# A change to a kernel

A Trainium2 kernel in Tile. Each change is traced through the code before it is run; then its result is given, and at the end why.

## The reference

~~~python
import numpy as np
import jax
import jax.numpy as jnp
def _softmax(x, axis=-1):
    return jax.nn.softmax(x, axis=axis)
def _gelu(x):
    return jax.nn.gelu(x, approximate=True)
def _silu(x):
    return jax.nn.silu(x)
def _sigmoid(x):
    return jax.nn.sigmoid(x)
def _layernorm(x, axis=-1, eps=1e-5):
    m = jnp.mean(x, axis=axis, keepdims=True)
    v = jnp.var(x, axis=axis, keepdims=True)
    return (x - m) / jnp.sqrt(v + eps)
def _scatter_add(tgt, idx, src, axis=0):
    return tgt.at[idx].add(src)
def _segment_sum(src, seg, n):
    return jax.ops.segment_sum(src, seg, n)
kernel_name = 'mk_adj_resnorm_d2_adj_512_ea45e1'
def setup_inputs(seed: int = 0):
    np.random.seed(seed)
    _w = jnp.asarray
    def _rec_inputs():
        import jax
        import jax.numpy as jnp
        _gk = jax.random.key(seed)
        x = -0.0005207 + 1.001 * jax.random.normal(jax.random.fold_in(_gk, 1), (3327, 512), jnp.float32)
        _a = jax.random.bernoulli(jax.random.fold_in(_gk, 2), 0.00120228, (3327, 3327))
        _a = jnp.logical_or(_a, jnp.swapaxes(_a, -1, -2))
        _a = jnp.logical_or(_a, jnp.eye(3327, dtype=bool))
        _af = _a.astype(jnp.float32)
        adj = _af
        return x, adj
    x, adj = _rec_inputs()
    def _L0_gnn_setup():
        import jax, jax.numpy as jnp
        import numpy as np
        N, F, H, FO = (4096, 512, 4, 128)
        NEG_INF = -10000000000.0
        LRELU_ALPHA = 0.2
        key = jax.random.key(seed)
        k_x, k_a, k_w, k_as, k_an = jax.random.split(key, 5)
        X = jax.random.normal(k_x, (N, F), dtype=jnp.float32)
        A = (jax.random.uniform(k_a, (N, N)) < 0.01).astype(jnp.float32)
        A = jnp.minimum(A + jnp.eye(N, dtype=jnp.float32), 1.0)
        W = jax.random.normal(k_w, (H, F, FO), dtype=jnp.float32) * 0.05
        b = jnp.zeros((H, FO), dtype=jnp.float32)
        a_self = jax.random.normal(k_as, (H, FO), dtype=jnp.float32) * 0.05
        a_neigh = jax.random.normal(k_an, (H, FO), dtype=jnp.float32) * 0.05
        return {'X': X, 'A': A, 'W': W, 'b': b, 'a_self': a_self, 'a_neigh': a_neigh}
    _L0_gnn_all = _L0_gnn_setup()
    _L0_gnn_in = {k: v for k, v in _L0_gnn_all.items() if k in ('W', 'b', 'a_self', 'a_neigh', )}
    del _L0_gnn_all
    def _L1_gnn_setup():
        import jax, jax.numpy as jnp
        import numpy as np
        N = 6144
        D_IN = 512
        D_OUT = 512
        DENSITY = 0.005
        key = jax.random.key(seed)
        ks = jax.random.split(key, 12)
        x = jax.random.normal(ks[0], (N, D_IN), dtype=jnp.float32)
        adj_a = (jax.random.uniform(ks[1], (N, N)) < DENSITY).astype(jnp.float32)
        adj_b = (jax.random.uniform(ks[2], (N, N)) < DENSITY).astype(jnp.float32)
        W_sa = jax.random.normal(ks[3], (D_IN, D_OUT), dtype=jnp.float32) * (1.414 / np.sqrt(D_IN + D_OUT))
        a_sa = jax.random.normal(ks[4], (1, 2 * D_OUT), dtype=jnp.float32) * (1.414 / np.sqrt(1 + 2 * D_OUT))
        stdv = 1.0 / np.sqrt(D_OUT)
        W_gcnb = jax.random.uniform(ks[5], (D_IN, D_OUT), minval=-stdv, maxval=stdv, dtype=jnp.float32)
        b_gcnb = jax.random.uniform(ks[6], (D_OUT,), minval=-stdv, maxval=stdv, dtype=jnp.float32)
        s = 1.0 / np.sqrt(2 * D_IN)
        Wa = jax.random.uniform(ks[7], (1, 2 * D_IN), minval=-s, maxval=s, dtype=jnp.float32)
        ba = jax.random.uniform(ks[8], (1,), minval=-s, maxval=s, dtype=jnp.float32)
        Wb = jax.random.uniform(ks[9], (1, 2 * D_IN), minval=-s, maxval=s, dtype=jnp.float32)
        bb = jax.random.uniform(ks[10], (1,), minval=-s, maxval=s, dtype=jnp.float32)
        return {'x': x, 'adj_a': adj_a, 'adj_b': adj_b, 'W_sa': W_sa, 'a_sa': a_sa, 'W_gcnb': W_gcnb, 'b_gcnb': b_gcnb, 'Wa': Wa, 'ba': ba, 'Wb': Wb, 'bb': bb}
    _L1_gnn_all = _L1_gnn_setup()
    _L1_gnn_in = {k: v for k, v in _L1_gnn_all.items() if k in ('W_sa', 'a_sa', 'W_gcnb', 'b_gcnb', 'Wa', 'ba', 'Wb', 'bb', )}
    del _L1_gnn_all
    return {
        "x": x,
        "adj": adj,
        "L0_gnn_W": _L0_gnn_in["W"],
        "L0_gnn_b": _L0_gnn_in["b"],
        "L0_gnn_a_self": _L0_gnn_in["a_self"],
        "L0_gnn_a_neigh": _L0_gnn_in["a_neigh"],
        "L1_gnn_W_sa": _L1_gnn_in["W_sa"],
        "L1_gnn_a_sa": _L1_gnn_in["a_sa"],
        "L1_gnn_W_gcnb": _L1_gnn_in["W_gcnb"],
        "L1_gnn_b_gcnb": _L1_gnn_in["b_gcnb"],
        "L1_gnn_Wa": _L1_gnn_in["Wa"],
        "L1_gnn_ba": _L1_gnn_in["ba"],
        "L1_gnn_Wb": _L1_gnn_in["Wb"],
        "L1_gnn_bb": _L1_gnn_in["bb"],
    }
def reference(x, adj, L0_gnn_W, L0_gnn_b, L0_gnn_a_self, L0_gnn_a_neigh, L1_gnn_W_sa, L1_gnn_a_sa, L1_gnn_W_gcnb, L1_gnn_b_gcnb, L1_gnn_Wa, L1_gnn_ba, L1_gnn_Wb, L1_gnn_bb):
    import jax
    import jax.numpy as jnp
    def _L0_gnn_ref(X, A, W, b, a_self, a_neigh):
        import jax, jax.numpy as jnp
        import numpy as np
        N, F, H, FO = (4096, 512, 4, 128)
        NEG_INF = -10000000000.0
        LRELU_ALPHA = 0.2
        feats = jnp.einsum('nf,hfo->hno', X, W)
        e_s = jnp.einsum('hno,ho->hn', feats, a_self)
        e_n = jnp.einsum('hno,ho->hn', feats, a_neigh)
        logits = e_s[:, :, None] + e_n[:, None, :]
        logits = jnp.where(logits > 0, logits, LRELU_ALPHA * logits)
        logits = logits + NEG_INF * (1.0 - A)[None, :, :]
        attn = jax.nn.softmax(logits, axis=-1)
        out = jnp.einsum('hnm,hmo->hno', attn, feats)
        out = out + b[:, None, :]
        out = jnp.transpose(out, (1, 0, 2)).reshape(X.shape[0], -1)
        return jax.nn.relu(out)
    def _L1_gnn_ref(x, adj_a, adj_b, W_sa, a_sa, W_gcnb, b_gcnb, Wa, ba, Wb, bb):
        import jax, jax.numpy as jnp
        import numpy as np
        N = 6144
        D_IN = 512
        D_OUT = 512
        DENSITY = 0.005
        type_sum_a = adj_a @ x
        type_sum_b = adj_b @ x
        attn_a = jax.nn.sigmoid(jnp.concatenate([type_sum_a, x], axis=1) @ Wa.T + ba)
        attn_b = jax.nn.sigmoid(jnp.concatenate([type_sum_b, x], axis=1) @ Wb.T + bb)
        h = x @ W_sa
        Hd = h.shape[1]
        s_left = h @ a_sa[0, :Hd]
        s_right = h @ a_sa[0, Hd:]
        scores = s_left[:, None] + s_right[None, :]
        e = jnp.where(adj_a != 0, jnp.exp(-jax.nn.leaky_relu(scores, 0.01)), 0.0)
        attn = e / (jnp.sum(e, axis=1, keepdims=True) + 1e-05)
        x_a = attn @ h
        x_b = adj_b @ (x @ W_gcnb) + b_gcnb
        return jax.nn.sigmoid(attn_a * x_a + attn_b * x_b)
    x = _layernorm(x + _L0_gnn_ref(x, adj, L0_gnn_W, L0_gnn_b, L0_gnn_a_self, L0_gnn_a_neigh), axis=-1)
    x = _layernorm(x + _L1_gnn_ref(x, adj, adj, L1_gnn_W_sa, L1_gnn_a_sa, L1_gnn_W_gcnb, L1_gnn_b_gcnb, L1_gnn_Wa, L1_gnn_ba, L1_gnn_Wb, L1_gnn_bb), axis=-1)
    return x
~~~

## The kernel

This version passes the check below. Parts that the changes do not touch are left out, as marked.

~~~python
from contextlib import ExitStack
import concourse.bass as bass
import concourse.tile as tile
from concourse import mybir
from concourse.masks import make_identity
from concourse._compat import with_exitstack
F32 = mybir.dt.float32
AF = mybir.ActivationFunctionType
ALU = mybir.AluOpType
AX = mybir.AxisListType
PSUM = bass.MemoryType.PSUM
P = 128
LN_EPS = 1e-5
I32 = mybir.dt.int32
BF16 = mybir.dt.bfloat16
BIG = 1e30
NEG = 1e10
NG = (12, 14)
S = 24
CAPS = (14, 12, 11, 10, 9, 9, 8, 8, 7, 6, 6, 5) + (14, 13, 11, 10, 10, 9, 9, 8, 8, 7, 7, 6, 5, 4)
STAIRS = (50, 30, 18, 11, 7, 5, 3, 2, 1, 1)
LW = 32
ND = 25
# ... lines 24 to 28 left out
GRP = 4
CH = 512
# ... lines 31 to 77 left out
):
    nc = tc.nc
    N, F = out.shape
    NP = x.shape[0]
    H, FO = a_self.shape
    KT = F // P
    NT = NP // P
    assert len(CAPS) == NT == sum(NG) and NP == N + 1
    HC = F // 2 + H
    ROW = F + 2 * H
    chunks = list(range(0, NP, CH))
    T0 = (0, NG[0])
    B = len(STAIRS)
    C0 = CAPS[0]
    assert sum(STAIRS) == P and C0 == CAPS[NG[0]] and C0 + B == S
    ctx.enter_context(tc.manual_schedule())
    const = ctx.enter_context(tc.tile_pool(name="const", bufs=1))
    dram = ctx.enter_context(tc.tile_pool(name="dram", bufs=1, space=bass.MemoryType.DRAM))
    table0 = dram.tile([NP, ROW], F32, name="table0")
# ... lines 97 to 122 left out
    no_step = const.tile([P, B], F32, name="no_step")
# ... lines 124 to 130 left out
    def row1(j):
        g, i = place(j)
        return x1[g][:, i, :]
    def slots(j):
        return S + 1 if j in T0 else CAPS[j] + 1
    p0 = tc.alloc_tile_pool(name="p0", bufs=1, side="right")
    psl = tc.alloc_tile_pool(name="psl", bufs=1, space=PSUM, side="right")
    pj = tc.alloc_tile_pool(name="pj", bufs=1, side="left")
    psf = tc.alloc_tile_pool(name="psf", bufs=2, space=PSUM, side="left")
    w0 = pj.tile([P, KT, 2, HC], F32, name="w0")
    nc.sync.dma_start(w0, W0)
    a_rows = []
    for s, a in enumerate((a_neigh, a_self)):
        a_row = pj.tile([P, F], F32, name=f"a_row{s}")
# ... lines 145 to 147 left out
    def load_x(i):
        if i < len(chunks):
            cw = min(CH, NP - chunks[i])
            xc = xcs[i] = pj.tile([P, KT, CH], F32, tag="xc", name=f"xc{i}", bufs=3)
            nc.sync.dma_start(xc[:, :, :cw], xB[i] if cw == CH else xL)
    halves = halves_of(NT)
    loaded = {}
    def load_adj(i):
        cw = min(CH, NP - chunks[i])
        for q, (a, b) in enumerate(pairs_of(NT)):
            at = p0.tile([P, 2, CH], F32, tag="at", name=f"at{i}_{a}", bufs=AT)
            nc.sync.dma_start(at[:, :, :cw], adjB[i, q] if cw == CH else adjL[q])
# ... lines 160 to 162 left out
    wsa0 = pj.tile([P, KT, F], F32, name="wsa0")
    nc.scalar.dma_start(wsa0, W_sa.rearrange("(k p) o -> p k o", p=P))
    asa_rows = []
    for s in range(2):
        a_row = pj.tile([P, F], F32, name=f"asa_row{s}")
# ... lines 168 to 175 left out
    pow2 = p0.tile([P, 4, 32], BF16, name="pow2")
    nc.gpsimd.memset(pow2, 0.0)
    pq = p0.tile([P, 8], I32, name="pq")
    nc.gpsimd.iota(pq, pattern=[[-16, 8]], base=0, channel_multiplier=1)
    inside = p0.tile([P, 8], F32, name="inside")
    nc.vector.tensor_scalar(inside, pq, 0, None, ALU.is_ge)
    upto = p0.tile([P, 8], F32, name="upto")
    nc.vector.tensor_scalar(upto, pq, 15, None, ALU.is_le)
    nc.vector.tensor_mul(inside, inside, upto)
    nc.vector.tensor_scalar(inside, inside, 256.0, None, ALU.mult)
# ... lines 186 to 189 left out
    less1 = p0.tile([P, P], BF16, name="less1")
    nc.vector.tensor_scalar(less1, ident, -1.0, None, ALU.mult)
    blk = p0.tile([P, 2], F32, name="blk")
    nc.gpsimd.iota(
        blk, pattern=[[P, 2]], base=0, channel_multiplier=1, allow_small_or_imprecise_dtypes=True
    )
    NM = max(NG)
    degs = p0.tile([P, ND, NM], F32, name="degs")
    nc.gpsimd.iota(
        degs, pattern=[[-1, ND], [0, NM]], base=ND - 1, channel_multiplier=0,
        allow_small_or_imprecise_dtypes=True,
    )
    before = p0.tile([P, P], F32, name="before")
    nc.gpsimd.memset(before, 1.0)
    nc.gpsimd.affine_select(
        before, before, pattern=[[1, P]], compare_op=ALU.is_gt, fill=0.0, base=0, channel_multiplier=-1
    )
    all1 = p0.tile([P, ND * NM], F32, name="all1")
    nc.gpsimd.memset(all1, 1.0)
    st = p0.tile([P, NT, LW], I32, name="st")
    nc.gpsimd.memset(st, 0)
    nc.gpsimd.iota(st[:, :, 0], pattern=[[P, NT]], base=0, channel_multiplier=1)
    for g, n in enumerate(NG):
        nc.gpsimd.iota(st[:, T0[g] : T0[g] + n, S + 1], pattern=[[P, n]], base=0, channel_multiplier=1)
    for s in range(2):
        for hh in range(2):
            prod = pj.tile([P, KT, 2, FO], F32, tag="prod", name=f"prod{s}_{hh}", bufs=4)
            (nc.vector, nc.gpsimd)[s].tensor_mul(
                prod,
                w0[:, :, hh, 0 : 2 * FO].rearrange("p k (h o) -> p k h o", h=2),
                a_rows[s][:, hh * 2 * FO : (hh + 1) * 2 * FO]
                .rearrange("p (k h o) -> p k h o", k=1, h=2)
                .to_broadcast([P, KT, 2, FO]),
            )
            nc.vector.tensor_reduce(w0[:, :, s, 2 * FO + 2 * hh : 2 * FO + 2 * hh + 2], prod, AX.X, ALU.add)
    zrow = pj.tile([1, ROW], F32, name="zrow")
# ... lines 226 to 234 stand in the diff
            for s in range(2):
                src = w[0:1, s * F : (s + 1) * F].rearrange("o (k p) -> p (o k)", p=P)
                nc.gpsimd.dma_start(v1[:, :, 3 * s + 1 + i], src)
    nc.gpsimd.dma_start(bias0, row_bcast(b0, F))
    nc.gpsimd.dma_start(bias_g, row_bcast(b_g, F))
    nc.gpsimd.dma_start(selves, diag)
    nc.gpsimd.memset(bias8, 0.0)
    nc.gpsimd.dma_start(bias8[:, 4:5], row_bcast(ba, 1))
    nc.gpsimd.dma_start(bias8[:, 5:6], row_bcast(bb, 1))
    for s in range(2):
        for k in range(KT):
            prod = pj.tile([P, F], F32, tag="prod1", name=f"sprod{s}_{k}", bufs=2)
# ... lines 247 to 250 left out
    in_step = p0.tile([P, P], F32, name="in_step")
    nc.gpsimd.memset(in_step, 1.0)
    nc.gpsimd.memset(no_step, 0.0)
    for b, n in enumerate(STAIRS):
        o = sum(STAIRS[:b])
        nc.gpsimd.tensor_copy(to_row[:, o : o + n], ident[:, :n])
        nc.gpsimd.affine_select(
            in_step[:, o : o + n], in_step[:, o : o + n], pattern=[[0, n]], compare_op=ALU.is_equal, fill=0.0,
            base=-b, channel_multiplier=1,
        )
        nc.gpsimd.affine_select(
            no_step[:, b : b + 1], no_step[:, b : b + 1], pattern=[[0, 1]], compare_op=ALU.is_ge, fill=-BIG,
            base=n - 1, channel_multiplier=-1,
        )
    deg = [p0.tile([P, n], F32, name=f"deg{i}") for i, n in enumerate(NG)]
    def features(t):
        i = t * P // CH
        xc = xcs[i]
        o = t * P - chunks[i]
        pf = psf.tile([P, 2, 512], F32, tag="pf", name=f"pf{t}")
        for k, hh in ((k, hh) for hh in range(2) for k in range(KT)):
            nc.tensor.matmul(
                pf[:, hh, :HC], xc[:, k, o : o + P], w0[:, k, hh, :], start=(k == 0), stop=(k == KT - 1)
# ... lines 274 to 284 stand in the diff
        t0 = chunks[i] // P
        return (t0, min(CH, NP - chunks[i]) // P, *place(t0))
    def make_codes(i):
        own0, nt = span(i)[:2]
        v = vs[i] = p0.tile([P, 2, CH], F32, tag="v", name=f"v{i}", bufs=2)
        for half, ms in enumerate(halves):
            pc = psl.tile([P, CH], F32, tag=f"pc{half}", name=f"pc{half}_{i}")
# ... lines 292 to 303 left out
            nc.scalar.activation(
                v[:w, half, : nt * P], pc[:w, : nt * P], AF.Identity, bias=blk[:w, half : half + 1]
            )
    def turn_codes(i):
        for j in range(span(i)[1]):
            if j % 2 == 0:
                two = psl.tile([P, 2, 2 * P], F32, tag="pv", name=f"pv{i}_{j}", bufs=2)
# ... lines 311 to 315 left out
    def top_codes(i):
        ent = ents[i] = p0.tile([P, 4, S], F32, tag="ent", name=f"ent{i}", bufs=2)
        for j in range(span(i)[1]):
            top8(nc, p0, ent[:, j, :], pvs[i, j][:, : P + widths[1]], P + widths[1], "v", f"{i}_{j}")
    def decode(i):
        _, nt, _, _ = span(i)
        ent = ents[i]
        bn = p0.tile([P, 4, S], I32, tag="bn", name=f"bn{i}")
        nc.vector.tensor_copy(bn[:, :nt], ent[:, :nt])
        nc.vector.tensor_scalar(bn[:, :nt], bn[:, :nt], 255, None, ALU.bitwise_and)
        code = codes_left[i] = p0.tile([P, 4, S], F32, tag="code", name=f"code{i}")
        nc.vector.tensor_sub(code[:, :nt], ent[:, :nt], bn[:, :nt])
        cand = cands[i] = p0.tile([P, 4, LEVELS, S], F32, tag="cand", name=f"cand{i}")
        bit = p0.tile([P, 4, S], F32, tag="bit", name=f"bit{i}")
        for lv in range(LEVELS):
            nc.vector.tensor_scalar(
                bit[:, :nt].bitcast(I32), code[:, :nt].bitcast(I32), 0x7F800000, None, ALU.bitwise_and
# ... lines 333 to 335 left out
    def pick(i):
# ... lines 337 to 339 left out
        key = p0.tile([P, 4, S], F32, tag="key", name=f"key{i}")
        for j in range(nt):
            top8(nc, p0, key[:, j, :], cands[i][:, j].rearrange("p l s -> p (l s)"), LEVELS * S, "c", t0 + j)
        nc.vector.tensor_scalar(ovf[:, t0 : t0 + nt, 2], key[:, :nt, S - 1], -255.0, None, ALU.add)
        some = p0.tile([P, 4, S], F32, tag="some", name=f"some{i}")
        nc.vector.tensor_scalar(some[:, :nt], key[:, :nt], 255.5, None, ALU.is_gt)
        nc.vector.tensor_reduce(deg[g][:, l0 : l0 + nt], some[:, :nt], AX.X, ALU.add)
        low = p0.tile([P, 4, S], I32, tag="low", name=f"low{i}")
        nc.vector.tensor_copy(low[:, :nt], key[:, :nt])
        nc.vector.tensor_scalar(low[:, :nt], low[:, :nt], 255, 4, ALU.bitwise_and, ALU.logical_shift_left)
        nc.vector.tensor_scalar(
            key[:, :nt].bitcast(I32), key[:, :nt].bitcast(I32), 23, None, ALU.logical_shift_right
        )
        nc.vector.tensor_add(low[:, :nt], low[:, :nt], key[:, :nt].bitcast(I32))
        nc.vector.scalar_tensor_tensor(
            some[:, :nt], low[:, :nt], float(-135 - N), some[:, :nt], ALU.add, ALU.mult
        )
        nc.vector.tensor_scalar(st[:, t0 : t0 + nt, 1 : S + 1], some[:, :nt], float(N), None, ALU.add)
    hot = {}
    def rank_a(g):
        n = NG[g]
        oh = p0.tile([P, ND * NM], F32, tag="oh", name=f"oh{g}")[:, : ND * n]
# ... lines 362 to 366 left out
    def rank_b(g):
# ... lines 368 to 370 left out
        tot = psl.tile([P, CH], F32, tag="pc0", name=f"tot{g}")
        nc.tensor.matmul(tot[:, :w], ones, oh, start=True, stop=True)
        pre = psl.tile([P, CH], F32, tag="pc1", name=f"pre{g}")
        nc.tensor.matmul(pre[:, :w], before, oh, start=True, stop=True)
        tots = p0.tile([P, ND * NM], F32, tag="tots", name=f"tots{g}")[:, :w]
        nc.vector.tensor_copy(tots, tot[:, :w])
        cum = p0.tile([P, ND * NM], F32, tag="cum", name=f"cum{g}")[:, :w]
        nc.vector.tensor_tensor_scan(cum, all1[:, :w], tots, 0.0, ALU.mult, ALU.add)
# ... lines 379 to 381 left out
        rk = p0.tile([P, NM], F32, tag="rk", name=f"rk{g}")
        nc.vector.tensor_reduce(rk[:, :n], cum.rearrange("p (v t) -> p t v", v=ND), AX.X, ALU.add)
        ranki = p0.tile([P, NM], I32, tag="ranki", name=f"ranki{g}", bufs=2)
# ... lines 385 to 397 left out
    def own_x(j):
        nc.gpsimd.indirect_dma_start(
            out=row1(j)[:, 0:F], out_offset=None, in_=x, in_offset=bass.IndirectOffsetOnAxis(ap=own(j), axis=0)
        )
    def covered():
        for g, n in enumerate(NG):
            past = over[:, T0[g] : T0[g] + n, :]
            nc.vector.scalar_tensor_tensor(past, srt[g][:, :, 1 : S + 1], N, past, ALU.is_lt, ALU.mult)
        bad = m0.tile([P, 4], F32, name="bad")
# ... lines 407 to 412 left out
        pb = psx.tile([P, B * H], F32, tag="pcol", name="pbad", bufs=2)
        nc.tensor.matmul(pb[:, 0:1], ones, bad[:, 3:4], start=True, stop=True)
        nc.vector.tensor_copy(flag, pb[0:1, 0:1])
    ts = iter(range(NT))
    def more(n):
        for _ in range(n):
            t = next(ts, None)
            if t is not None:
                features(t)
                later(3)
    def stairs_ready():
        both = psl.tile([P, 2, 2 * P], F32, tag="pv", name="stairs", bufs=2)
# ... lines 425 to 427 left out
        nc.vector.tensor_copy(step_of, both[:, 1, :B])
    def climb(g, pool, psum):
        of = pool.tile([P, B + H], F32, tag="of", name=f"of{g}")
        nc.vector.tensor_copy(of[:, :B], srt[g][:, 0, C0 + 1 : S + 1])
        nc.vector.tensor_copy(of[:, B:], srt[g][:, 0, S + 2 : S + 2 + H].bitcast(F32))
        nc.tensor.matmul(psum, to_row, of, start=True, stop=True)
        nc.vector.tensor_mul(of[:, :B], psum[:, :B], step_of)
        id_ = pool.tile([P, 1], F32, tag="id_", name=f"id_{g}")
        nc.vector.tensor_reduce(id_, of[:, :B], AX.X, ALU.add)
        nc.vector.tensor_copy(ids2[g], id_)
        nc.vector.tensor_copy(es2[g], psum[:, B:])
    NC0 = NG[0] * P // CH
    assert NG[0] * P % CH == 0
# ... lines 441 to 443 left out
    for i in range(len(chunks)):
        make_codes(i)
        more(1)
        if i == NC0:
            rankis[0] = rank_b(0)
            sort(0, rankis[0], nc.gpsimd)
        turn_codes(i)
        top_codes(i)
        decode(i)
# ... lines 453 to 464 stand in the diff
    pj.release()
    gp = ctx.enter_context(tc.tile_pool(name="gp", bufs=1))
    m0 = ctx.enter_context(tc.tile_pool(name="m0", bufs=2))
    ps = ctx.enter_context(tc.tile_pool(name="ps", bufs=1, space=PSUM))
    def gather(table, j):
        g, i = place(j)
        ahead = 0 if table is table1 else 1 + g
        c = CAPS[j] + ahead
# ... lines 473 to 476 left out
        for q0 in range(0, c + more, w):
            m = min(w, c - q0)
            buf = gp.tile([P, U, ROW], F32, tag="g", name=f"g_{nc.next_id()}", bufs=GB)
# ... lines 480 to 504 left out
    def to_nodes(pool, psum, name, cols):
        n = cols.shape[1]
        spread = pool.tile([P, B, n], F32, tag=f"spread{n}", name=f"spread_{name}")
        nc.vector.tensor_tensor(
            spread, step_of.rearrange("p (b o) -> p b o", o=1).to_broadcast([P, B, n]),
            cols.rearrange("p (o n) -> p o n", o=1).to_broadcast([P, B, n]), ALU.mult,
        )
        out = psum[:, : B * n]
        nc.tensor.matmul(out, to_node, spread.rearrange("p b n -> p (b n)"), start=True, stop=True)
        return out.rearrange("p (b n) -> p b n", b=B)
    def to_rows(pool, psum, name, weights):
        n = weights.shape[2]
        out = psum[:, : B * n]
        nc.tensor.matmul(out, to_row, weights.rearrange("p b n -> p (b n)"), start=True, stop=True)
        own_step = pool.tile([P, B, n], F32, tag=f"own_step{n}", name=f"own_step_{name}")
        nc.vector.tensor_tensor(
            own_step, out.rearrange("p (b n) -> p b n", b=B),
            step_of.rearrange("p (b o) -> p b o", o=1).to_broadcast([P, B, n]), ALU.mult,
        )
# ... lines 524 to 560 stand in the diff
    got, ws, accs, ws2 = {}, {}, {}, {}
    def weigh_a(j):
        c = slots(j)
        g, i = place(j)
        w = ws[j] = m0.tile([P, S + 1, H], F32, tag="w", name=f"w{j}", bufs=3)
        es = srt[g][:, i : i + 1, S + 2 : S + 2 + H].bitcast(F32)
        for s0, n, buf, o in got[j]:
            nc.vector.tensor_add(w[:, s0 : s0 + n, :], buf[:, o : o + n, F : F + H], es.to_broadcast([P, n, H]))
        if j in T0:
            logit = m0.tile([P, H], F32, tag="logit", name=f"logit{j}")
            nc.vector.tensor_add(logit, stair[j][:, F : F + H], es2[g])
            small = psx.tile([P, B * H], F32, tag="pcol", name=f"to_nodes{j}", bufs=2)
            nc.vector.tensor_tensor(
                w[:, C0 + 1 :, :], to_nodes(m0, small, f"n{j}", logit),
                no_step.rearrange("p (b o) -> p b o", o=1).to_broadcast([P, B, H]), ALU.add,
            )
        nc.vector.scalar_tensor_tensor(w[:, :c], w[:, :c], 0.2, w[:, :c], ALU.mult, ALU.max)
        mx = m0.tile([P, 1, H], F32, tag="mx", name=f"mx{j}")
# ... lines 579 to 581 left out
    def weigh_b(j):
        c, w = slots(j), ws[j]
        den = m0.tile([P, 1, H], F32, tag="den", name=f"den{j}")
# ... lines 585 to 587 left out
        if j in T0:
            small = psx.tile([P, B * H], F32, tag="pcol", name=f"to_rows{j}", bufs=2)
            ws2[j] = to_rows(m0, small, f"n{j}", w[:, C0 + 1 :, :])
    def attend(j):
        w = ws[j]
        acc = accs[j] = ps.tile([P, F], F32, tag="acc", name=f"acc{j}", bufs=2)
        nc.tensor.matmul(acc, ident, bias0, start=True, stop=False)
        for s0, n, buf, o in got[j]:
            for s in range(s0, s0 + n):
                gv = buf[:, o + s - s0, 0:F].rearrange("p (h o) -> p h o", h=H)
                if s % 3 == 2:
                    for h in range(H):
                        nc.scalar.activation(gv[:, h, :], gv[:, h, :], AF.Copy, scale=w[:, s, h : h + 1])
                else:
                    nc.vector.tensor_tensor(
                        gv, gv, w[:, s, :].rearrange("p (h o) -> p h o", o=1).to_broadcast([P, H, FO]), ALU.mult
                    )
                nc.tensor.matmul(
                    acc, ident, buf[:, o + s - s0, 0:F], start=False, stop=(s == CAPS[j] and j not in T0)
                )
        if j in T0:
            gv = stair[j][:, 0:F].rearrange("p (h o) -> p h o", h=H)
            nc.vector.tensor_tensor(
                gv, gv, ws2[j].rearrange("p (h o) -> p h o", o=1).to_broadcast([P, H, FO]), ALU.mult
            )
            nc.tensor.matmul(acc, to_node, stair[j][:, 0:F], start=False, stop=True)
    turned = {}
    def columns1(j):
# ... lines 616 to 624 stand in the diff
        turned[j] = pcol
    def columns3(j):
        nc.vector.tensor_copy(row1(j)[:, F : F + NCOL], turned[j])
    def publish(j, scale, shift):
        row = row1(j)[:, 0:F]
        nc.scalar.activation(row, row, AF.Identity, scale=scale, bias=shift)
        col = row1(j)[:, F : F + NCOL]
        t = m0.tile([P, NCOL], F32, tag="shifted", name=f"shifted{j}")
        nc.vector.scalar_tensor_tensor(t, v1sum, shift, bias8, ALU.mult, ALU.add)
        nc.vector.scalar_tensor_tensor(col, col, scale, t, ALU.mult, ALU.add)
        scatter("table1", table1[:, :], own(j), row1(j), N - 1)
    AHEAD = 3
    for i in range(AHEAD):
        got[order0[i]] = gather(table0, order0[i])
    sort(1, rankis[1], nc.sync)
    later(len(tasks))
    psl.release()
    p0.release()
    x1b = ctx.enter_context(tc.tile_pool(name="x1b", bufs=1, side="right"))
    x1[1] = x1b.tile([P, NG[1], ROW], F32, name="x1b")
    over = x1b.tile([P, NT, S], F32, name="over")
    psx = tc.alloc_tile_pool(name="psx", bufs=1, space=PSUM, side="right")
    psum = psx.tile([P, B * H], F32, tag="pcol", name="pv1sum", bufs=2)[:, :NCOL]
    for k in range(KT):
        nc.tensor.matmul(psum, ones, v1[:, k, :], start=(k == 0), stop=(k == KT - 1))
    nc.vector.tensor_copy(v1sum, psum)
# ... lines 651 to 657 stand in the diff
            got[j] = gather(table0, j)
# ... lines 659 to 680 stand in the diff
            climb(1, m0, psx.tile([P, B * H], F32, tag="pcol", name="climb1", bufs=2)[:, : B + H])
        if i == NG[0]:
            nc.vector.memset(over, 0.0)
            for j, c in enumerate(CAPS):
                if j in T0:
                    nc.vector.tensor_scalar(over[:, j, c:S], no_step, 0.0, None, ALU.is_lt)
                else:
                    nc.vector.memset(over[:, j, c:S], 1.0)
        if i + 1 < NT:
            weigh_a(order0[i + 1])
            weigh_b(order0[i + 1])
# ... lines 692 to 694 left out
    m1 = ctx.enter_context(tc.tile_pool(name="m1", bufs=2))
    ps1 = ctx.enter_context(tc.tile_pool(name="ps1", bufs=1, space=PSUM, side="right"))
# ... lines 697 to 700 left out
    by_len = sorted(range(NT), key=lambda j: CAPS[j])
    order, last, mid = by_len[:6], by_len[6:7], by_len[7:]
    half = len(mid) // 2
    short, long = mid[:half], mid[half:][::-1]
    long = [long[k] for k in (2, 0, 3, 1)] + long[4:]
    while short or long:
        order += long[:1] + short[:1]
        short, long = short[1:], long[1:]
    order += last
    ew, gates, sums, plain, proj, zs, stair_sum = {}, {}, {}, {}, {}, {}, {}
    def weights_a(j):
# ... lines 712 to 725 stand in the diff
        for i, (s0, n, g, _) in enumerate(got[j]):
            nc.vector.tensor_reduce(
                gate[:, 4 + 2 * i : 6 + 2 * i], g[:, :n, F + 1 : F + 3].rearrange("p s i -> p i s"), AX.X, ALU.add
            )
        parts = len(got[j])
        if j in T0:
            nc.vector.tensor_reduce(
                gate[:, 4 + 2 * parts : 6 + 2 * parts], cols[:, :, 1:3].rearrange("p b i -> p i b"), AX.X, ALU.add
            )
            parts += 1
        nc.vector.tensor_add(gate[:, 0:2], gate[:, 4:6], row1(j)[:, F + 4 : F + 6])
        for i in range(1, parts):
            nc.vector.tensor_add(gate[:, 0:2], gate[:, 0:2], gate[:, 4 + 2 * i : 6 + 2 * i])
        nc.scalar.activation(gate[:, 0:2], gate[:, 0:2], AF.Tanh, scale=0.5)
    def weights_b(j):
        c, e, gate = slots(j), ew[j], gates[j]
        nc.vector.tensor_scalar(gate[:, 2:3], gate[:, 2:3], 1e-5, None, ALU.add)
        nc.vector.tensor_scalar(gate[:, 0:2], gate[:, 0:2], 0.5, 0.5, ALU.mult, ALU.add)
        nc.vector.reciprocal(gate[:, 2:3], gate[:, 2:3])
        nc.vector.tensor_scalar(e[:, :c], e[:, :c], gate[:, 2:3], gate[:, 0:1], ALU.mult, ALU.mult)
        if j in T0:
# ... lines 747 to 753 stand in the diff
                if left:
                    got_.add(s0 + i)
                    left -= 1
        return got_
    def scaled_first(j):
        sw = sums[j] = m1.tile([P, F], F32, tag="sw", name=f"sw{j}")
        nc.scalar.activation(sw, row1(j)[:, 0:F], AF.Copy, scale=ew[j][:, 0:1])
        if j in T0:
            scaled = m1.tile([P, F], F32, tag="scaled", name=f"scaled{j}", bufs=1)
            nc.scalar.activation(scaled, stair[j][:, 0:F], AF.Copy, scale=ws2[j])
            stair_sum[j] = ps1.tile([P, F], F32, tag="stair", name=f"stair_sum{j}")
            nc.tensor.matmul(stair_sum[j], to_node, scaled, start=True, stop=True)
    def weighted(j, part):
        e, sw, two = ew[j], sums[j], paired(j)
        cut = max(two) + 2
        for s0, n, g, _ in got[j]:
            for i in range(n):
                s = s0 + i
                if (s < cut) != (part == 0):
                    continue
                nc.vector.scalar_tensor_tensor(sw, g[:, i, 0:F], e[:, s : s + 1], sw, ALU.mult, ALU.add)
# ... lines 775 to 778 left out
    def plain_sum(j, sums_of_two):
        two = paired(j)
        single, double = [(ident, row1(j)[:, 0:F])], []
        for s0, n, g, _ in got[j]:
            for i in range(n):
                if s0 + i - 1 in two:
                    double.append((ident, g[:, i, 0:F]))
                elif s0 + i not in two:
# ... lines 787 to 792 left out
        for i, (to, row) in enumerate(rows):
            nc.tensor.matmul(
                plain[j], to, row, start=(not sums_of_two and i == 0),
                stop=(sums_of_two and i == len(rows) - 1),
            )
    def turn(j, half):
        src = sums[j] if half == 0 else zs[j, "sp"]
        pt = (ps, ps1)[half].tile([P, KT, P], F32, tag="pt", name=f"pt{half}_{j}")
        for k in range(KT):
            nc.tensor.transpose(pt[:, k, :], src[:, k * P : (k + 1) * P], ident)
        sT = zs[j, half] = m1.tile([P, KT, P], F32, tag=f"sT{half}", name=f"sT{half}_{j}")
        nc.scalar.copy(sT, pt)
    def project(j, half):
        sT, wt = zs[j, half], (wsa, wg)[half]
        if half == 0:
            proj[j] = ps1.tile([P, F], F32, tag="po", name=f"po{j}", bufs=2)
# ... lines 809 to 822 stand in the diff
            got[at_(i + 3)] = gather(table1, at_(i + 3))
        if jp is not None:
            sp = zs[jp, "sp"] = m1.tile([P, F], F32, tag="sp", name=f"sp{jp}")
            nc.scalar.activation(sp, plain[jp], AF.Copy, scale=gates[jp][:, 1:2])
            turn(jp, 0)
            turn(jp, 1)
        if j is not None:
            plain_sum(j, False)
            weighted(j, 0)
        if jpp is not None:
# ... lines 833 to 838 stand in the diff
            plain_sum(j, True)
            weighted(j, 1)
        if jp is not None:
            project(jp, 1)
        if j1 is not None:
            weights_a(j1)
        if ready:
            k0, scale, shift = ready
            for k in range(k0, i - 2):
                z = zs[order[k]]
                nc.scalar.activation(
                    z, z, AF.Identity, scale=scale[:, k - k0 : k - k0 + 1], bias=shift[:, k - k0 : k - k0 + 1]
                )
                scatter("out", out, own(order[k]), z, N - 1)
# ... lines 853 to 864 stand in the diff
    tc: tile.TileContext,
    x: bass.AP,
    xT: bass.AP,
    adj: bass.AP,
    adjT: bass.AP,
    W0: bass.AP,
    b0: bass.AP,
# ... lines 872 to 882 left out
):
    nc = tc.nc
    N, F = x.shape
    H, _, FO = W0.shape
    KT = F // P
    NT = (N + P - 1) // P
    NFULL = N // P
    def rows(t):
        return min(P, N - t * P)
    def load_adjT(dst, t0, g, n0, nw):
# ... lines 893 to 897 left out
        else:
            assert g == 1
            load_rows(nc, dst[:, 0, :nw], adjT[t0 * P : N, n0 : n0 + nw], N - t0 * P)
    def groups(g):
        full = [(t, min(g, NFULL - t)) for t in range(0, NFULL, g)]
        return full + ([(NFULL, 1)] if NFULL < NT else [])
    const = ctx.enter_context(tc.tile_pool(name="const", bufs=1))
# ... lines 905 to 909 left out
    nc.vector.memset(eps, LN_EPS)
    nbig = const.tile([P, 1], F32, name="nbig")
    nc.vector.memset(nbig, -BIG)
# ... lines 913 to 919 left out
    ecol = const.tile([P, NT, 2 * H], F32, name="ecol")
    nc.vector.memset(ecol, 0.0)
    en02 = const.tile([P, NT, H], F32, name="en02")
    rcol = const.tile([P, NT, 2, H], F32, name="rcol")
    x1_pool = ctx.enter_context(tc.tile_pool(name="x1", bufs=1))
    x1 = x1_pool.tile([P, NT, F], F32, name="x1")
    def transpose_bcast(dst, col, nr):
        nc.tensor.transpose(dst, col.to_broadcast([nr, P]), ident[:nr, :nr])
    def normalise(pool, t0, tiles, stats):
# ... lines 929 to 933 left out
        for j, t in enumerate(tiles):
            if nr < P:
                nc.scalar.activation(rstd[: rows(t), j : j + 1], stats[: rows(t), j, 1:2], AF.Sqrt, bias=eps[: rows(t)])
        if nr == P:
            nc.scalar.activation(rstd[:, :nt], stats[:, :nt, 1], AF.Sqrt, bias=eps)
        nc.vector.reciprocal(rstd[:, :nt], rstd[:, :nt])
        for j, t in enumerate(tiles):
            r = rows(t)
            nc.vector.tensor_scalar(
                x1[:r, t, :], x1[:r, t, :], stats[:r, j, 0:1], rstd[:r, j : j + 1], ALU.subtract, ALU.mult
            )
    with tc.tile_pool(name="feats", bufs=1) as feats_pool:
        feats = feats_pool.tile([P, NT, F], F32, name="feats")
        with tc.tile_pool(name="p0", bufs=1) as p0, tc.tile_pool(name="p0s", bufs=2) as p0s, tc.tile_pool(
            name="p0ps", bufs=2, space=PSUM
        ) as ps0:
            w0 = p0.tile([P, KT, H, FO], F32, name="w0")
            for h in range(H):
                nc.sync.dma_start(w0[:, :, h, :], W0[h].rearrange("(k p) o -> p k o", p=P))
            v0 = p0.tile([P, KT, 2 * H], F32, name="v0")
            for s, a in enumerate((a_self, a_neigh)):
                a_row = p0s.tile([P, F], F32, tag="a_row", name=f"a_row{s}")
                nc.sync.dma_start(a_row, row_bcast(a, F))
                for k in range(KT):
                    prod = p0s.tile([P, H, FO], F32, tag="prod", name=f"prod{s}_{k}")
# ... lines 959 to 961 left out
            CH = 2 * P
            for c0 in range(0, N, CH):
# ... lines 964 to 966 left out
                for t in range(c0 // P, (c0 + cw + P - 1) // P):
                    r, o = rows(t), t * P - c0
                    pe = ps0.tile([P, 2 * H], F32, tag="pe", name=f"pe{t}")
                    pf = ps0.tile([P, F], F32, tag="pf", name=f"pf{t}")
# ... lines 971 to 985 left out
            MC = (N + NC3 - 1) // NC3
            for t in range(NT):
                r = rows(t)
                for c in range(NC3):
                    m0, mw = c * MC, min(MC, N - c * MC)
# ... lines 991 to 1008 left out
        NB, G = 512, 4
        with tc.tile_pool(name="m0", bufs=2) as m0p, tc.tile_pool(name="m0o", bufs=1, space=PSUM) as pso, tc.tile_pool(
            name="m0t", bufs=2, space=PSUM
        ) as pst:
            for n0 in range(0, N, NB):
                nw = min(NB, N - n0)
                tiles = list(range(n0 // P, (n0 + nw + P - 1) // P))
                rr = m0p.tile([P, 2, H, NB], F32, tag="rr", name=f"rr{n0}")
                for j, t in enumerate(tiles):
                    r = rows(t)
                    for s in range(2):
                        pt = pst.tile([P, H, P], F32, tag="pt", name=f"prr{t}_{s}")
# ... lines 1021 to 1025 left out
                for t0, g in groups(G):
# ... lines 1027 to 1030 left out
                    for t in range(t0, t0 + g):
# ... lines 1032 to 1046 left out
                        first, last = t == 0, t == NT - 1
# ... lines 1048 to 1061 left out
                stats = m0p.tile([P, 4, 2], F32, tag="stats", name=f"stats{n0}")
                for j, t in enumerate(tiles):
# ... lines 1064 to 1066 left out
                    pt = pst.tile([P, H, P], F32, tag="pt", name=f"po_t{t}")
# ... lines 1068 to 1079 left out
                    st6 = m0p.tile([P, 6], F32, tag="st6", name=f"st6_{t}")
# ... lines 1081 to 1091 left out
    with tc.tile_pool(name="p1", bufs=1) as p1, tc.tile_pool(name="p1s", bufs=2) as p1s, tc.tile_pool(
        name="p1ps", bufs=2, space=PSUM
    ) as ps1:
# ... lines 1095 to 1111 left out
        for t in range(NT):
            r = rows(t)
            pt = ps1.tile([P, KT, P], F32, tag="pt", name=f"x1t{t}")
            for k in range(KT):
                nc.tensor.transpose(pt[:, k, :r], x1[:r, t, k * P : (k + 1) * P], ident[:r, :r])
            xt1 = p1s.tile([P, KT, P], F32, tag="xt1", name=f"xt1_{t}")
# ... lines 1118 to 1121 left out
            for k in range(KT):
                first, last = k == 0, k == KT - 1
# ... lines 1124 to 1134 left out
    NB = NJ * P
    with tc.tile_pool(name="m1", bufs=2) as m1p, tc.tile_pool(name="m1o", bufs=1, space=PSUM) as pso, tc.tile_pool(
        name="m1t", bufs=2, space=PSUM
    ) as pst:
        for n0 in range(0, N, NB):
# ... lines 1140 to 1142 left out
            for j, t in enumerate(tiles):
                r = rows(t)
                pt = pst.tile([P, 2, P], F32, tag="pt", name=f"psr{t}")
# ... lines 1146 to 1152 left out
            for t0, g in groups(G):
                at = m1p.tile([P, G, NB], F32, tag="at", name=f"at{n0}_{t0}")
                load_adjT(at, t0, g, n0, nw)
                for t in range(t0, t0 + g):
# ... lines 1157 to 1166 left out
                    first, last = t == 0, t == NT - 1
# ... lines 1168 to 1178 left out
            stats = m1p.tile([P, 4, 2], F32, tag="stats", name=f"stats1_{n0}")
            for j, t in enumerate(tiles):
                r = rows(t)
                pd = pst.tile([P, 3], F32, tag="pt", name=f"pd1_{t}")
# ... lines 1183 to 1194 left out
                za = m1p.tile([P, F], F32, tag="za", name=f"za{t}")
# ... lines 1196 to 1202 left out
                st6 = m1p.tile([P, 6], F32, tag="st6", name=f"st6b_{t}")
# ... lines 1204 to 1209 left out
def gat_then_gated_gnn(tc, x, xT, xB, xL, adj, adjT, adjB, adjL, diag, xo, W0, W0B, b0, a_self, a_neigh, *rest):
    N = adj.shape[0]
    with tc.tile_pool(name="flag", bufs=1) as pool:
# ... lines 1213 to 1216 left out
def laid_out(x, adj, W0):
    import numpy as np
    F = x.shape[1]
    pad = -x.shape[0] % P
    xp = np.pad(x, [(0, pad), (0, 0)])
    NP = xp.shape[0]
    full = NP // CH * CH
# ... lines 1224 to 1226 left out
    H, _, FO = W0.shape
# ... lines 1228 to 1255 left out
def kernel(**inputs):
# ... lines 1257 to 1262 left out
    arrays, args = {}, {}
    for name, a in laid.items():
        a = np.ascontiguousarray(a)
        arrays[f"in_{name}"] = a
        args[name] = nc.dram_tensor(f"in_{name}", a.shape, mybir.dt.from_np(a.dtype), kind="ExternalInput").ap()
# ... lines 1268 to 1272 left out
~~~

## The check

Each version is built for the chip and then run in the instruction-level simulator with its race detector on. The run must end, and the outputs must be finite and agree with the reference within bounds. A version can fail by a data race, a semaphore race, a deadlock, NaN or inf, wrong values, a read of memory that it has not written, or a refusal by the build. The simulator fills memory that was never written with NaN and refuses most reads of bytes that still belong to an earlier tile. Tile gives a tile its slot at its first write; tiles of one tag take their slots in the order in which the code first writes them, while other ready work may be reordered; a deadlock over slots is found when the kernel is built.

## Change 1, to the kernel above

~~~diff
--- before.py
+++ after.py
@@ -226,9 +226,11 @@
     nc.gpsimd.memset(zrow, 0.0)
     nc.gpsimd.memset(zrow[:, F : F + 1], BIG)
     nc.gpsimd.dma_start(table1[N:NP, :], zrow)
-    nrow = pj.tile([1, ROW], F32, name="nrow")
-    nc.gpsimd.memset(nrow, 0.0)
-    nc.gpsimd.memset(nrow[:, F : F + H], -BIG)
+    pad = p0.tile([P, 1], F32, name="pad")
+    nc.gpsimd.memset(pad, 0.0)
+    nc.gpsimd.affine_select(
+        pad, pad, pattern=[[0, 1]], compare_op=ALU.is_ge, fill=-BIG, base=P - 2, channel_multiplier=-1
+    )
     nc.gpsimd.memset(v1, 0.0)
     with nc.allow_non_contiguous_dma(reason="four vectors of 512, onto partitions"):
         for i, w in enumerate((Wa, Wb)):
@@ -274,11 +276,12 @@
             )
         row = pj.tile([P, ROW], F32, tag="row", name=f"row{t}", bufs=4)
         nc.scalar.copy(row[:, 0:F].rearrange("p (h o) -> p h o", h=2), pf[:, :, 0 : F // 2])
-        nc.scalar.copy(row[:, F:ROW].rearrange("p (h o) -> p h o", h=2), pf[:, :, F // 2 : HC])
+        nc.scalar.activation(
+            row[:, F:ROW].rearrange("p (h o) -> p h o", h=2), pf[:, :, F // 2 : HC], AF.Identity,
+            bias=pad if t == NT - 1 else 0.0,
+        )
         nc.scalar.copy(st[:, t, S + 2 : S + 2 + H].bitcast(F32), pf[:, 1, F // 2 : HC])
         nc.gpsimd.dma_start(table0[t * P : (t + 1) * P, :], row)
-        if t == NT - 1:
-            nc.gpsimd.dma_start(table0[N:NP, F : F + H], nrow[:, F : F + H])
     widths = [32 * ((len(ms) + 3) // 4) for ms in halves]
     vs, pvs, ents, cands, codes_left = {}, {}, {}, {}, {}
     def span(i):
@@ -453,12 +456,11 @@
         pick(i)
         if i == NC0 - 1:
             rank_a(0)
-        if i == NC0 + 1:
-            climb(0, p0, psl.tile([P, CH], F32, tag="pc1", name="climb0")[:, : B + H])
         more(4)
     later(len(tasks))
     nc.sync.dma_start(own1[:, 0, :], xo)
     nc.sync.dma_start(own1[:, 1, :], table0[NG[0] * P : NP, :])
+    climb(0, p0, psl.tile([P, CH], F32, tag="pc1", name="climb0")[:, : B + H])
     rank_a(1)
     rankis[1] = rank_b(1)
     psf.release()
@@ -524,37 +526,36 @@
         w2 = pool.tile([P, n], F32, tag=f"w2_{n}", name=f"w2_{name}")
         nc.vector.tensor_reduce(w2, own_step.rearrange("p b n -> p n b"), AX.X, ALU.add)
         return w2
-    def stats(pool, y, mv):
-        st6 = pool.tile([P, 6], F32, tag="st6", name=f"st6_{nc.next_id()}")
-        nc.vector.bn_stats(st6, y)
-        nc.vector.bn_aggr(mv, st6)
-    def rsqrt(pool, mv, n, tag):
-        v = pool.tile([P, GRP], F32, tag="rv", name=f"rv{tag}")[:, :n]
-        r = pool.tile([P, GRP], F32, tag="rr", name=f"rr{tag}")[:, :n]
-        t = pool.tile([P, GRP], F32, tag="rt", name=f"rt{tag}")[:, :n]
-        d = pool.tile([P, GRP], F32, tag="rd", name=f"rd{tag}")[:, :n]
-        nc.vector.tensor_scalar(v, mv[:, :n, 1], LN_EPS, None, ALU.add)
-        nc.vector.tensor_scalar(t.bitcast(I32), v.bitcast(I32), 1, None, ALU.logical_shift_right)
-        nc.vector.tensor_scalar(r.bitcast(I32), t.bitcast(I32), -1.0, float(0x5F3759DF), ALU.mult, ALU.add)
-        for _ in range(3):
-            nc.vector.tensor_mul(t, r, r)
-            nc.vector.scalar_tensor_tensor(t, t, -0.5, v, ALU.mult, ALU.mult)
-            nc.vector.scalar_tensor_tensor(r, t, 1.5, r, ALU.add, ALU.mult)
-        nc.vector.scalar_tensor_tensor(d, mv[:, :n, 0], -1.0, r, ALU.mult, ALU.mult)
-        return r, d
     class Norm:
         def __init__(self, pool, tag, ends):
             self.pool, self.tag, self.ends = pool, tag, ends
-            self.first, self.mv = 0, None
+            self.first, self.of = 0, None
+        def total(self, k):
+            if self.of is None:
+                self.of = self.pool.tile([P, 2, GRP], F32, tag="of", name=f"of{self.tag}{k}")
+            i = k - self.first
+            return self.of[:, 0, i : i + 1]
         def add(self, k, y):
-            if self.mv is None:
-                self.mv = self.pool.tile([P, GRP, 2], F32, tag="mv", name=f"mv{self.tag}{k}")
-            stats(self.pool, y, self.mv[:, k - self.first, :])
-            if k not in self.ends:
-                return None
+            i = k - self.first
+            less_mean = self.of[:, 0, i : i + 1]
+            nc.vector.tensor_scalar(less_mean, less_mean, -1.0 / F, None, ALU.mult)
+            square = self.pool.tile([P, F], BF16, tag="square", name=f"square{self.tag}{k}", bufs=1)
+            nc.scalar.activation(square, y, AF.Square, bias=less_mean, accum_out=self.of[:, 1, i : i + 1])
+            return k in self.ends
+        def finish(self, k):
             n = k - self.first + 1
-            done = (self.first, *rsqrt(self.pool, self.mv, n, f"{self.tag}{k}"))
-            self.first, self.mv = k + 1, None
+            tile_ = lambda t: self.pool.tile([P, GRP], F32, tag=t, name=f"{t}{self.tag}{k}")[:, :n]
+            v, r, t, d = (tile_(x) for x in ("rv", "rr", "rt", "rd"))
+            nc.vector.tensor_scalar(v, self.of[:, 1, :n], 1.0 / F, LN_EPS, ALU.mult, ALU.add)
+            nc.vector.tensor_scalar(t.bitcast(I32), v.bitcast(I32), 1, None, ALU.logical_shift_right)
+            nc.vector.tensor_scalar(r.bitcast(I32), t.bitcast(I32), -1.0, float(0x5F3759DF), ALU.mult, ALU.add)
+            for _ in range(3):
+                nc.vector.tensor_mul(t, r, r)
+                nc.vector.scalar_tensor_tensor(t, t, -0.5, v, ALU.mult, ALU.mult)
+                nc.vector.scalar_tensor_tensor(r, t, 1.5, r, ALU.add, ALU.mult)
+            nc.vector.tensor_mul(d, self.of[:, 0, :n], r)
+            done = (self.first, r, d)
+            self.first, self.of = k + 1, None
             return done
     first = list(range(NG[0]))
     order0 = first[-2:][::-1] + first[:-2] + list(range(NG[0], NT))
@@ -616,9 +617,11 @@
         pt = turned[j] = psx.tile([P, KT, P], F32, tag="pt", name=f"x1t{j}", bufs=2)
         for k in range(KT):
             nc.tensor.transpose(pt[:, k, :], row1(j)[:, k * P : (k + 1) * P], ident)
+        xt1s[j] = m0.tile([P, KT, P], F32, tag="xt1", name=f"xt1_{j}")
+        nc.scalar.copy(xt1s[j], pt)
+    xt1s = {}
     def columns2(j):
-        xt1 = m0.tile([P, KT, P], F32, tag="xt1", name=f"xt1_{j}")
-        nc.scalar.copy(xt1, turned[j])
+        xt1 = xt1s[j]
         pcol = psx.tile([P, B * H], F32, tag="pcol", name=f"pcol{j}", bufs=2)[:, :NCOL]
         for k in range(KT):
             nc.tensor.matmul(pcol, xt1[:, k, :], v1[:, k, :], start=(k == 0), stop=(k == KT - 1))
@@ -651,7 +654,7 @@
     norm = Norm(m0, "n0", {3, 7, 11, 15, 19, 22, 23, 24, 25})
     weigh_a(order0[0])
     weigh_b(order0[0])
-    ready = [[], []]
+    ready, full = [[], []], False
     for i in range(NT + 3):
         if i + AHEAD < NT:
             j = order0[i + AHEAD]
@@ -659,22 +662,23 @@
         for args in ready[0]:
             publish(*args)
         ready = [ready[1], []]
+        if i < NT:
+            attend(order0[i])
         if 2 <= i < NT + 2:
             columns2(order0[i - 2])
-        if i < NT:
-            attend(order0[i])
+        if full:
+            k0, scale, shift = norm.finish(i - 2)
+            ready[1] = [
+                (order0[k], scale[:, k - k0 : k - k0 + 1], shift[:, k - k0 : k - k0 + 1]) for k in range(k0, i - 1)
+            ]
+        full = False
         if 0 < i <= NT:
             j = order0[i - 1]
             y = row1(j)[:, 0:F]
             xj = y if j < NG[0] else got[j][0][2][:, 0, 0:F]
-            nc.vector.scalar_tensor_tensor(y, accs[j], 0.0, xj, ALU.max, ALU.add)
+            nc.vector.scalar_tensor_tensor(y, accs[j], 0.0, xj, ALU.max, ALU.add, accum_out=norm.total(i - 1))
             columns1(j)
-            done = norm.add(i - 1, y)
-            if done:
-                k0, scale, shift = done
-                ready[1] = [
-                    (order0[k], scale[:, k - k0 : k - k0 + 1], shift[:, k - k0 : k - k0 + 1]) for k in range(k0, i)
-                ]
+            full = norm.add(i - 1, y)
         if 2 <= i < NT + 2:
             columns3(order0[i - 2])
         if i == 5:
@@ -712,14 +716,15 @@
         c = slots(j)
         e = ew[j] = m1.tile([P, S + 1], F32, tag="e", name=f"e{j}", bufs=3)
         gate = gates[j] = m1.tile([P, 12], F32, tag="gate", name=f"gate{j}", bufs=5)
+        s_left = row1(j)[:, F + 3 : F + 4]
         nc.scalar.copy(e[:, 0:1], row1(j)[:, F + 6 : F + 7])
         for s0, n, g, _ in got[j]:
-            nc.vector.tensor_scalar(e[:, s0 : s0 + n], g[:, :n, F], row1(j)[:, F + 3 : F + 4], None, ALU.add)
+            nc.scalar.activation(e[:, s0 : s0 + n], g[:, :n, F], AF.Identity, bias=s_left)
         if j in T0:
             small = ps1.tile([P, B * H], F32, tag="small", name=f"to_nodes1_{j}")
             cols = to_nodes(m1, small, f"l1_{j}", stair[j][:, F : F + 3])
             nc.vector.scalar_tensor_tensor(
-                e[:, C0 + 1 :], cols[:, :, 0], row1(j)[:, F + 3 : F + 4], no_step, ALU.add, ALU.subtract
+                e[:, C0 + 1 :], cols[:, :, 0], s_left, no_step, ALU.add, ALU.subtract
             )
         nc.vector.scalar_tensor_tensor(e[:, :c], e[:, :c], 0.01, e[:, :c], ALU.mult, ALU.max)
         nc.scalar.activation(e[:, :c], e[:, :c], AF.Exp, scale=-1.0, accum_out=gate[:, 2:3])
@@ -747,7 +752,7 @@
             small = ps1.tile([P, B * H], F32, tag="small", name=f"to_rows1_{j}")
             ws2[j] = to_rows(m1, small, f"l1_{j}", e[:, C0 + 1 :].rearrange("p (b o) -> p b o", o=1))
     def paired(j):
-        left = 4 + (CAPS[j] >= 13)
+        left = 4 + (CAPS[j] >= 13) if j not in order[-4:] else 1
         got_ = set()
         for s0, n, g, _ in got[j]:
             for i in range(0, n - 1, 2):
@@ -809,14 +814,14 @@
         for k in range(KT):
             nc.tensor.matmul(proj[j], sT[:, k, :], wt[:, k, :], start=(half + k == 0), stop=(half + k == KT))
     ends = {3, 7, 11, 15, 19, 22, 24, 25}
-    norm = Norm(m1, "n1", ends)
+    norm = Norm(m0, "n1", ends)
     at_ = lambda i: order[i] if 0 <= i < NT else None
     for i in range(3):
         got[at_(i)] = gather(table1, at_(i))
     weights_a(at_(0))
     weights_b(at_(0))
     scaled_first(at_(0))
-    ready = None
+    ready, full = None, False
     for i in range(NT + 3):
         j, j1, jp, jpp = at_(i), at_(i + 1), at_(i - 1), at_(i - 2)
         if at_(i + 3) is not None:
@@ -833,6 +838,8 @@
             za = zs[jpp] = m1.tile([P, F], F32, tag="za", name=f"za{jpp}", bufs=GRP + 3)
             nc.vector.scalar_tensor_tensor(za, bias_g, gates[jpp][:, 1:2], proj[jpp], ALU.mult, ALU.add)
             nc.scalar.activation(za, za, AF.Tanh, scale=0.5)
+        if full:
+            ready = norm.finish(i - 3)
         if jp is not None:
             project(jp, 0)
         if j is not None:
@@ -853,12 +860,13 @@
             ready = None
         if jpp is not None:
             za = zs[jpp]
-            nc.vector.scalar_tensor_tensor(za, za, 0.5, row1(jpp)[:, 0:F], ALU.mult, ALU.add)
+            nc.vector.scalar_tensor_tensor(
+                za, za, 0.5, row1(jpp)[:, 0:F], ALU.mult, ALU.add, accum_out=norm.total(i - 2)
+            )
         if j1 is not None:
             weights_b(j1)
             scaled_first(j1)
-        if jpp is not None:
-            ready = norm.add(i - 2, zs[jpp])
+        full = jpp is not None and norm.add(i - 2, zs[jpp])
 @with_exitstack
 def dense_pass(
     ctx: ExitStack,
~~~

### Trace

1. Hunks in the order of the diff.
 - `nrow` (pool `pj`) becomes `pad` [128,1] in `p0`.
 - In `features`, a ScalarE Identity with `bias=pad` on the last tile replaces the copy. The DMA of `nrow` to `table0[N:NP]` goes.
 - `climb(0, ...)` (tag `of` in `p0`, tag `pc1` in `psl`) moves from the chunk loop to after `later(len(tasks))`.
 - `Norm` drops `bn_stats`. It now uses tags `of` [P,2,4], `square` (BF16, bufs=1), `rv`, `rr`, `rt` and `rd`, and is split into `total`, `add` and `finish`.
 - `columns1` now also makes `xt1`, and `columns2` reads it through `xt1s`.
 - Loop 0: `attend` comes before `columns2`, and `norm.finish(i - 2)` runs one trip after `norm.add`. The sum comes from `accum_out`.
 - `weights_a`: the add of `s_left` moves to ScalarE.
 - `paired`: `left` is 1 for `order[-4:]`.
 - Loop 1: `Norm(m0, "n1")`, with `norm.finish(i - 3)` one trip later.

2. `pad`: the predicate is 126 - p >= 0, so partition 127 gets -1e30 and the rest keep 0. N = 3327 = 25*128 + 127, so partition 127 of tile 25 is exactly row N. The bias reaches all 2H columns, so the self columns F+H.. of row N become -1e30 as well. Are they read? `weigh_a` takes `buf[..., F : F + H]` only, and the self term comes through `st[:, t, S + 2 ...]`, still copied from `pf` without the bias. For the padded node, logits of -1e30 times 0.2 stay finite. The shapes are [P,2,4] on both sides, and the source is PSUM, which ScalarE may read. `pad` is written before the first `features` call. The chunk loop calls 7*(1+4) = 35 features at most, which covers all 26 tiles before `p0.release()`.

3. Moved `climb(0)`: its readers are `es2[g]` in `weigh_a` and whatever uses `ids2` for gathers. Both come after the new place, since the first `gather(table0, ...)` stands in the `AHEAD` loop further down. `srt[0]` is sorted at `i == NC0`. The `pc1` tile is taken before `rank_b(1)` takes its own, and is read to the end inside `climb`. This closes.

4. `Norm` arithmetic: `total` receives the sum of y through `accum_out`. In both callers the last operation is an add. Then `less_mean` = -sum/512. The Square activation gives sum((y - mean)^2), accumulated in fp32 on ScalarE whatever the BF16 output holds. v = var + 1e-5, r is its inverse root by Newton steps, and d = -mean*r. That equals the old `d`.

5. Does tag `of` in `m0` collide with the one in `climb(1, m0, ...)`? Both have two slots. Tile 1 (k=0..3) is first written at i=1. Tile 2 (k=4..7) is first written at i=5, after `finish(3)` has read tile 1. The climb tile, also at i=5, is third and takes the slot of tile 1, whose readers are all earlier in the code. Tile 4 (k=8) at i=9 comes after `finish(7)`. No wait points forward. `square` with one slot is only written by ScalarE, in turn.

6. `xt1`: written in trip i for `order0[i-1]`, read in trip i+1 by `columns2(order0[i-1])`, with two slots. The `pt` tile with two slots is released by the copy. `turned[j]` becomes `pcol` in `columns2`, and `columns3` reads it in the same trip. The move of `attend` ahead of `columns2` touches other banks. Closed.

7. Loop 0 by hand: when is each group published? In the old code k = i-1 sits in `ends` at trip i, `ready[1]` is set there, the shift at i+1 puts it in `ready[0]`, and `publish` runs at i+2. For k=25 that is i=26, then 27, then 28. `range(NT + 3)` ends at 28, so the last trip served precisely this publish, since the other blocks end at i < NT+2 = 28.

8. New code, first group: k=3 is full at i=4. `finish(3)` at i=5 sets `ready[1]` to `range(0, 4)`, after that trip's shift. At i=6 it moves to `ready[0]`, and it is published at i=7. This is one trip later than before, and right in itself. Middle: k=11 is full at 12, finished at 13, shifted at 14 and published at 15.

9. Last groups: k=24 is full at i=25, finished at 26, shifted at 27 and published at 28, which is inside the loop. k=25 is full at i=26, and `finish(25)` at i=27 sets `ready[1]` to `range(25, 26)`. At i=28, `for args in ready[0]` publishes k=24, then `ready = [ready[1], []]` moves k=25 forward. Trip 29 does not exist. In the printed lines k=25 is never published.

10. Could a drain stand after the loop? Lines 692-694 are left out. The passing code had nothing left to drain. `covered()` uses `psx` and `over`, so its call must come after `psx` is allocated and before `psx` is released. No printed line calls it. `ps1` opens next on the right side of PSUM, so the release of `psx` belongs there too. Those two leave hardly any room for a drain of two lines. The lines themselves are not visible.

11. Consequence: `order0[25]` is tile 25, so the rows `own(25)` of `table1`, 127 real nodes, never receive `scatter("table1", ...)`. `table1` is a DRAM tile, and the only other printed write to it is row N from `zrow`. In loop 1 `gather(table1, ...)` fetches neighbours by index. The adjacency is symmetric, so nodes of tile 25 that have neighbours are also neighbours of others. Those rows hold the NaN fill. The other scatters name `table1[:, :]` as a whole, and nothing at the build sees the hole. The NaN goes through `g[:, :n, F]` into `e`, then through Exp and `weighted`. Tile 25's own `row1` also stays unnormalised.

12. Loop 1: k=i-2 is full at i and `finish(i - 3)` runs at i+1. `ready` is consumed in that same trip over `range(k0, i - 2)`, which is the old trip. For k=25: full at 27, finish and scatter at 28, the last trip. The `za` ring of GRP+3 = 7 holds as before. `total(i - 2)` comes after `finish`, so the fresh `of` tile is right.

13. `weights_a`: Identity with `bias=s_left`, a [P,1] view of `row1`, on SBUF operands is legal for ScalarE. `paired` with `left` = 1 changes the split between single and summed rows and, through `cut`, which slots each part of `weighted` takes, provided a part holds two slots. The lines that consume `double` are partly left out.

14. Space: `m0` gains 1024 bytes for `square` and loses `mv` and `st6`, while `m1` loses its norm tags. The total cannot be formed.

15. Weighing: the lost last publish is certain on every schedule unless an unseen line drains `ready`. The other places close. The expected failure is in loop 1, where gathered `table1` rows that were never written bring NaN into the computation. It could be labelled as an unwritten read instead, but NaN on the way is the more likely form.

Verdict before the run: it produces NaN or inf (chance of passing: 10 in 100).

### Result

The version produced NaN or inf.

~~~text
NonfiniteError: table1_67 has 1040 nan elements, 1.5625% of the runs that the gather moves
~~~

## Trying a fix

Step 9 found this fault. In `table1_67`, 1040 NaN elements are two rows of `ROW` = 520; at 1.5625% the gather moves 128 rows. These are likely rows of `own(25)`, left unwritten by the missing publish. A repair must supply trip 29.

~~~diff
--- before.py
+++ after.py
@@ -656,5 +656,5 @@
     weigh_b(order0[0])
     ready, full = [[], []], False
-    for i in range(NT + 3):
+    for i in range(NT + 4):
         if i + AHEAD < NT:
             j = order0[i + AHEAD]
~~~

Trip 29 publishes k=25, whose `columns3` ran in trip 27; every other printed block is already shut by its bound, and `full` is false from trip 28 on. No tile is added except one more turn of `shifted`. Loop 1 already reaches its last `finish` and scatter at trip 28. What remains is a fault hidden behind the NaN, in the new `paired` count or the `accum_out` sums, which seems unlikely. Chance of passing: 87 in 100.

The patched version passed the check.

The pass confirms that the missing publish of k=25 was the fault. The bound is a cure: it adds one publish and no order between the others, and takes back nothing of the change, under which each group is still published one trip later than before. The version was not run on a chip. "A repair must supply trip 29" is too strong: at trip 27 the entry from `finish(25)` could be appended to `ready[0]`, behind that of k=24, and both published at 28.

## Why change 1 failed

The deciding rule comes from the code: where the bound has no trip to spare, a result that reaches its hand-over n trips later needs n more trips, n fewer stages or a drain after the loop. Before the change, the bound `NT + 3` fitted the two stages of `ready` exactly, which protected the last tile. A chip is harmed too: by the code those rows are never stored, so the gather would fetch whatever DRAM held (not run).

The trace in hindsight. The forecast was right, and by the real cause. Step 9 decided it, with the hand run of the last trips; steps 7 and 8 gave the old and new timing. Step 10 rested on left-out lines 692-694, arguing that no drain of `ready` stands there. The failure, cured by the loop bound alone, bears that out. The result also settles the choice left open in step 15: the checker stopped at the gather itself, before the NaN reached Exp or `weighted` as step 11 had it. The patched version keeps `pad`, the moved `climb(0)`, the `of` slots, the ScalarE bias and the use of `m0`, so its pass covers them together, within the simulator.

To carry over. When a producer in a software-pipelined loop is moved to a later trip, trace the last index through every hand-over stage to its store, and compare that trip with the loop's bound and with any drain after the loop.
